# A change to a kernel

A Trainium2 kernel in raw Bass. Each change is traced through the code before it is run; then its result is given, and at the end why.

## The inputs

The reference program's inputs, by name, type and shape:

~~~text
x: float32 [4, 512, 512]
cond_2048: float32 [4, 512]
pos_BxS: int32 [4, 512]
mask_1x1xSxS_ff0: float32 [1, 1, 512, 512]
L0_cond_Wqkv: float32 [1536, 512]
L0_cond_q_bias: float32 [512]
L0_cond_v_bias: float32 [512]
L0_cond_scale_mul_log: float32 [1, 16, 1, 1]
L0_cond_Wproj: float32 [512, 512]
L0_cond_bproj: float32 [512]
L0_cond_Wada: float32 [3072, 512]
L0_cond_bada: float32 [3072]
L0_cond_Wfc1: float32 [2048, 512]
L0_cond_bfc1: float32 [2048]
L0_cond_Wfc2: float32 [512, 2048]
L0_cond_bfc2: float32 [512]
L1_cond_W_ada: float32 [1024, 512]
L1_cond_b_ada: float32 [1024]
L1_cond_Wq: float32 [512, 512]
L1_cond_Wkd: float32 [128, 512]
L1_cond_Wku: float32 [128, 128]
L1_cond_Wvu: float32 [128, 128]
L1_cond_Wo: float32 [512, 512]
L2_cond_ln1_w: float32 [512]
L2_cond_ln1_tw: float32 [512, 512]
L2_cond_ln2_w: float32 [512]
L2_cond_ln2_tw: float32 [512, 512]
L2_cond_Wq: float32 [512, 512]
L2_cond_Wk: float32 [64, 512]
L2_cond_Wv: float32 [64, 512]
L2_cond_Wo: float32 [512, 512]
L2_cond_Wg: float32 [2048, 512]
L2_cond_Wu: float32 [2048, 512]
L2_cond_Wd: float32 [512, 2048]
L3_cond_W1: float32 [8, 64, 256]
L3_cond_b1: float32 [8, 256]
L3_cond_W2: float32 [8, 256, 64]
L3_cond_b2: float32 [8, 64]
L3_cond_emb_W: float32 [512, 1024]
L3_cond_emb_b: float32 [1024]
L3_cond_ln_g: float32 [512]
L3_cond_ln_b: float32 [512]
L3_cond_out_W: float32 [512, 512]
L3_cond_out_b: float32 [512]
~~~

## The kernel

This version passes the check below. Parts that the changes do not touch are left out, as marked.

~~~python
from contextlib import ExitStack
import numpy as np
import concourse.bass as bass
from concourse import mybir
F32 = mybir.dt.float32
F32R = mybir.dt.float32r
I32 = mybir.dt.int32
ALU = mybir.AluOpType
ACT = mybir.ActivationFunctionType
AX = mybir.AxisListType
P = 128
B, T, C = 4, 512, 512
NT = T // P
NK = C // P
HID = 2048
BLK = 256
BIG = 3.0e38
COLS = 32
KB = 1024
ROOM = 72 * KB
(L0_SCALE1, L0_SHIFT1, L0_SCALE2, L0_SHIFT2, L1_SCALE, L1_SHIFT, L2_SCALE1, L2_SCALE2,
 L3_SCALE, L3_SHIFT) = range(10)
NMOD = 10
MOD_COND = (0, 1, 2, 3, 8, 9)
def f32(ap):
    return ap.bitcast(F32)
class Scope:
    def __init__(self, nc, ctx, tag):
        self.nc, self.ctx, self.tag, self.sems = nc, ctx, tag, []
    def sb(self, name, shape, dt=F32):
        return self.ctx.enter_context(self.nc.sbuf_tensor(f"{self.tag}_{name}", shape, dt))
    def room(self, R, name, shape, offset, dt=F32):
        return self.at(name, shape, dt, R.W0 + offset)
    def at(self, name, shape, dt, offset):
        return self.nc.alloc_sbuf_tensor_at(f"{self.tag}_{name}", shape, dt, offset=offset)
    def ps(self, name, shape, dt=F32):
        return self.ctx.enter_context(self.nc.psum_tensor(f"{self.tag}_{name}", shape, dt))
# ... lines 38 to 49 stand in the diff
    v.tensor_scalar(y.bitcast(I32), it, -1.0, float(magic), ALU.mult, ALU.add)
    v.drain()
def rsqrt_newton(v, y, x, a, it):
    v.tensor_tensor(a, y, y, ALU.mult)
    v.drain()
    v.scalar_tensor_tensor(a, a, -0.5, x, ALU.mult, ALU.mult)
    v.drain()
    v.scalar_tensor_tensor(y, a, 1.5, y, ALU.add, ALU.mult)
    v.drain()
def rsqrt_steps(v, *tiles):
    rsqrt_guess(v, *tiles)
    for _ in range(3):
        rsqrt_newton(v, *tiles)
def passes(hi_l, lo_l, hi_r, lo_r):
    return ((hi_l, hi_r), (hi_l, lo_r), (lo_l, hi_r))
def bcast_rows(ap, n=P):
    return bass.AP(ap.tensor, ap.offset, [[0, n]] + list(ap.ap))
def modulation_products(pe, rows, g, w, ps):
    src = rows[:, 0 if g in MOD_COND else 1]
    for k in range(NK):
        mm = pe.matmul(ps[k * COLS:(k + 1) * COLS, 0:C], src[:, k, :], w[:, k, :], start=True, stop=True)
    return mm
def modulation_sums(pe, pick, rows, ps):
    for m in range(NK):
        mm = pe.matmul(ps[:, m * B:(m + 1) * B], rows[:, m * P:(m + 1) * P], pick[:], start=True, stop=True)
    return mm
def variances(v, x, mv, eps, rms):
    if rms:
        v.tensor_tensor(x, mv[:, :, 0], mv[:, :, 0], ALU.mult)
        v.drain()
        v.scalar_tensor_tensor(x, x, eps, mv[:, :, 1], ALU.add, ALU.add)
    else:
        v.tensor_scalar_add(x, mv[:, :, 1], eps)
    v.drain()
def inverse_deviations(v, R, i, first, last, eps, rms):
    part = slice(first, last)
    tiles = (R.rs4[:, 1, part], R.rs4[:, 0, part], R.rs4[:, 2, part], R.rs4[:, 3, part].bitcast(I32))
    if i == 0:
        v.drain()
        for n in range(first, last):
            v.bn_aggr(R.mv[:, n, :], R.st6[:, n, :])
        v.drain()
    if i == 1:
        variances(v, R.rs4[:, 0, part], R.mv[:, part], eps, rms)
        rsqrt_guess(v, *tiles)
    if i in (2, 3, 4):
        rsqrt_newton(v, *tiles)
def padded_rows(pool, R, c32, c32_zero, c32_done):
    pool.memset(c32[:], 0.0).then_inc(c32_zero, 1)
    pool.wait_ge(c32_zero, 1)
    pool.tensor_copy(c32[:, 0, :, 0:B], R.sc[:])
    pool.tensor_copy(c32[:, 1, :, 0:B], R.cT[:]).then_inc(c32_done, 1)
def modulation_bias(v, R, g, ps):
    raw = ps[:, 0:NK * B].rearrange("p (m b) -> p m b", b=B)
    bias = R.mb[:, g, :, None].to_broadcast([P, NK, B])
    if g in (L0_SCALE1, L0_SCALE2, L1_SCALE, L3_SCALE):
        return v.scalar_tensor_tensor(R.M[:, g], raw, 1.0, bias, ALU.add, ALU.add)
    if g in (L2_SCALE1, L2_SCALE2):
        return v.scalar_tensor_tensor(R.M[:, g], raw, 1.0, bias, ALU.add, ALU.mult)
    return v.tensor_tensor(R.M[:, g], raw, bias, ALU.add)
GW = NK * 3 * P
QKV_AT = 4 * GW
def condition(nc, R, D, weights):
    with ExitStack() as ctx:
        S = Scope(nc, ctx, "cond")
        NL0, NW = 4, 3
        groups = list(range(NL0)) + [NMOD, NMOD + 1]
        RING = 4
        wh, wl = weights
        w = S.sb("w", [P, RING, NK, C])
        stage = S.sb("stage", [P, NW, GW])
        arow = S.sb("arow", [B, 2, C])
        brow = S.sb("brow", [B, 2, C])
        grow = S.room(R, "grow", [B, 4, C], 24 * KB)
        rows = S.sb("rows", [P, 2, C])
        pick = S.sb("pick", [P, B])
        c32 = S.sb("c32", [P, 1, NK, COLS])
        xn = S.room(R, "xn", [P, NT, C], 56 * KB)
# ... lines 128 to 148 left out
        with nc.Block() as block:
# ... lines 150 to 254 left out
            def _(v):
# ... lines 256 to 265 left out
                for i in range(5):
                    inverse_deviations(v, R, i, 0, NT, L0.eps, L0.rms)
# ... lines 268 to 302 left out
class Attn:
    def __init__(self, tag, D, NG, nk, eps, rms, scale, chunks_by_tile, masked, rope, gamma):
        self.tag, self.D, self.NG, self.nk, self.eps, self.rms = tag, D, NG, nk, eps, rms
# ... lines 306 to 323 left out
class Next:
    def __init__(self, eps, rms, scale_g, shift_g, weights, tiles, nm):
        self.eps, self.rms, self.scale_g, self.shift_g = eps, rms, scale_g, shift_g
# ... lines 327 to 333 left out
def attention(nc, R, D, L, scale_g, shift_g, nxt, fetched=()):
# ... lines 335 to 337 left out
    HD = L.D
# ... lines 339 to 348 left out
    is0, is1, is2 = L is L0, L is L1, L is L2
    NS = 2 if is2 else 3
# ... lines 351 to 353 left out
    with ExitStack() as ctx:
        S = Scope(nc, ctx, L.tag)
# ... lines 356 to 375 left out
        raw = S.room(R, "raw", [P, NT, NR, QKW], 16 * KB) if is2 else S.sb("raw", [P, NT, NR, QKW])
        if not is0:
            rawv = S.sb("rawv", [P, NT, VALL])
        SL = 2 if is0 else 4
# ... lines 380 to 387 left out
        PT = S.sb("PT", [P, 4, T]) if is2 else S.room(R, "PT", [P, 4, T], tail_at)
# ... lines 389 to 393 left out
        nmin = S.sb("nmin", [P, NP])
        ssum = S.sb("ssum", [P, NP])
        rinv = S.sb("rinv", [P, NP])
        if is2:
            stage, = fetched
        elif is1:
            stage = prob[:, 0:8].rearrange("p s t -> p (s t)").rearrange("p (r w) -> p r w", w=WCH)
        NM = nxt.nm
        if NM:
            pre_stage, pre_wh, pre_wl = nxt.tiles
            pre_hi = S.sem("pre_hi")
        else:
            pre_stage, = nxt.tiles
        pre_in = S.sem("pre_in")
        if L.masked:
            mask = S.sb("mask", [P, NT, L.width[-1]])
        beat = S.sb("beat", [P, NP])
        if is0:
            qb = S.sb("qb", [P, C])
            G = S.sb("G", [P, C])
            bG = S.sb("bG", [P, C])
            nrm = S.sb("nrm", [P, 4, 4 * 8])
            sq = xn[:].rearrange("p r c -> p (r c)").rearrange("p (t w) -> p t w", w=QKW)
        if L.rope:
            NTAB = NT if is1 else B * NT
            cosF = S.sb("cosF", [P, NTAB, HD])
            sinS = S.sb("sinS", [P, NTAB, HD]) if is1 else S.room(R, "sinS", [P, NTAB, HD], 68 * KB)
            rot = S.sb("rot", [P, NT, QKW]) if is1 else S.room(R, "rot", [P, NT, QKW], 44 * KB)
        if is1:
            ckh = S.sb("ckh", [P, T], F32R)
            ckl = S.sb("ckl", [P, T], F32R)
            farh = S.sb("farh", [P, 3, FAR], F32R)
            farl = S.sb("farl", [P, 3, FAR], F32R)
            farv = S.sb("farv", [P, 3, P])
            VF = S.sb("VF", [P, VS, 3, L.VW])
            wmod = S.room(R, "wmod", [P, 2, NK, C], 0)
            shift = S.sb("shift", [P, NK, B])
            wmod_in = [S.sem(f"wmod_in{i}") for i in range(2)]
            rows = S.room(R, "rows", [P, C], tail_at + 16 * KB)
            pick = S.sb("pick", [P, B])
            c32 = S.sb("c32", [P, 2, NK, COLS])
            c32_zero, c32_done = S.sem("c32_zero"), S.sem("c32_done")
            mod_mm, mod_done, mod_rows, mod_sum = (S.sem(n) for n in ("mod_mm", "mod_done", "mod_rows", "mod_sum"))
            GROUPS = (L2_SCALE1, L2_SCALE2, L3_SCALE, L3_SHIFT)
        psS = [S.ps(f"psS{i}", [P, 512]) for i in range(NS)]
        psT = [S.ps(f"psT{i}", [P, 512]) for i in range(2)]
        psO = [S.ps(f"psO{i}", [P, 512]) for i in range(NO)]
        psA = [S.ps(f"psA{i}", [P, 512]) for i in range(2)]
        w_in = [S.sem("w_in0"), S.sem("w_in1")]
        w_hi, w_lo, small_in = (S.sem(n) for n in ("w_hi", "w_lo", "small_in"))
        if is0:
            mask_in = S.sem("mask_in")
        xn_done, lnT_done, hf_done, hT_done = (S.sem(n) for n in ("xn_done", "lnT_done", "hf_done", "hT_done"))
        proj_done, raw_done, st_done, kst_done = (S.sem(n) for n in ("proj_done", "raw_done", "st_done", "kst_done"))
        qT_mm, kT_mm, qT_done, kT_done = (S.sem(n) for n in ("qT_mm", "kT_mm", "qT_done", "kT_done"))
        s_done, min_done, exp_done, rinv_done, p_done = (
            S.sem(n) for n in ("s_done", "min_done", "exp_done", "rinv_done", "p_done"))
        pT_mm, pT_done, pv_done, oh_done, ol_done = (
            S.sem(n) for n in ("pT_mm", "pT_done", "pv_done", "oh_done", "ol_done"))
        out_mm, out_done, g_in, xg_done = (S.sem(n) for n in ("out_mm", "out_done", "g_in", "xg_done"))
        ck_mm, ckh_done, ckl_done, v_mm, v_done = (
            S.sem(n) for n in ("ck_mm", "ckh_done", "ckl_done", "v_mm", "v_done"))
        chunks = split_chunks(WCOLS)
        WQ = C if is1 else 640
        EARLY = -(-o_wo // WCH)
        STACK_AT = (10, 11, 13, 14) if is0 else (10, 12, 13, 14)
        usual = {2: 0, 4: 1, 6: 2, 9: 3}
        PROJ_AT = {(0, s): 2 * NT + t for s, t in usual.items()}
        PROJ_AT.update({(NG - 1, s): 2 * NT + t for s, t in usual.items()})
        PROJ_AT.update({(NG - 2, 10): 2 * NT, (NG - 2, 11): 2 * NT + 1, (NG - 1, 0): NT + 2, (NG - 1, 1): NT + 3})
        V_AT = (7, 8)
        MOD_AT = (20, 22, 36, 38)
        OUT_AT = (9, 10, 11, 20) if is0 else (12, 13, 14, 15)
        NRAW = NT if is0 else NT + 3 if is1 else NT + 2
        NSMALL = 1 if is0 else 4 if is1 else 2
        PRE = 0 if is1 else NT
        FETCHED = 2 if is2 else 0
# ... lines 471 to 479 stand in the diff
            return n - (NG - 2) * GS - NORM0
        def s_bank(n):
            n = n % NTILE
            return NS - 2 if n == NTILE - 1 and NTILE % NS else n % NS
        def since(n):
            return next(d for d in range(1, NTILE) if s_bank(n - d) == s_bank(n))
        def w3(w, off, n, k):
            return w[:, off + k * n:off + (k + 1) * n]
        def jobs(n, first, more):
            hg, s = divmod(n, GS)
            todo = []
            if hg < NG:
                if is0:
                    g, x = divmod(PROJ_AT.get((hg if hg >= NG - 2 else 0, s), -1), NT)
                    if g >= 0 and (more or hg + g < NG):
                        todo.append(("proj", hg + g, x))
                if is0 and (more or hg + 1 < NG) and s in V_AT:
                    todo.append(("v", hg + 1, V_AT.index(s)))
                if not is0 and more and hg == NG - 1:
                    if 0 <= s - PROJ0 < NT:
                        todo.append(("proj", NG, s - PROJ0))
                    if 0 <= s - PROJ0 - NT < 2:
                        todo.append(("kv", NG, s - PROJ0 - NT))
                    if is1 and s - PROJ0 - NT == 2:
                        todo.append(("far", NG, 0))
            if is1 and first and n in MOD_AT:
                todo.append(("mod", 0, MOD_AT.index(n)))
            if is1 and first and n - 2 in MOD_AT:
                todo.append(("sum", 0, MOD_AT.index(n - 2)))
            if norm_step(n, more) in NORM_T:
                todo.append(("norm", 0, NORM_T.index(norm_step(n, more))))
            if more and is1 and hg == NG - 2 and s == NORM0 + NT + 2:
                todo.append(("ck", 0, 0))
            if not first and n in OUT_AT or n - NTILE in OUT_AT:
                todo.append(("out", 0, OUT_AT.index(n % NTILE)))
            if hg < NG and (more or hg < NG - 1):
                if not is0 and s == GS - 5:
                    todo += [("k", hg + 1, i) for i in range(L.nks)]
                if s >= GS - 4:
                    todo.append(("q", hg + 1, s - (GS - 4)))
                    if is0:
                        todo.append(("k", hg + 1, s - (GS - 4)))
            return todo
        START = (([] if PRE else [("norm", 0, t) for t in range(NT)]) + [("proj", 0, t) for t in range(NT)]
                 + ([("ck", 0, 0)] if is1 else [])
                 + ([("v", 0, 0), ("v", 0, 1)] + [("proj", 1, t) for t in range(NT)] if is0 else
                    [("kv", 0, 0), ("kv", 0, 1)] + ([("far", 0, 0)] if is1 else []))
                 + ([] if is0 else [("k", 0, i) for i in range(L.nks)]))
        for j in range(4):
            START += [("q", 0, j), ("k", 0, j)] if is0 else [("q", 0, j)]
        def banked(first, more, last):
            n_, out = 0, []
            for n in range(NTILE + (OUT_AT[-1] + 2 if last else 0)):
                out.append([(job, (n_ + i) % 2) for i, job in enumerate(jobs(n, first, more))])
                n_ += len(out[-1])
            return out
        def steps(first, more):
            before = [] if first else [((kind, hg - NG, x), i) for (kind, hg, x), i in banked(first, True, False)[-1]]
            for n, todo in enumerate(banked(first, more, not more)):
                m = n - LAG
                yield n, todo, before, None if (first and m < 0) or m > NTILE + CL else m
                before = todo
        with nc.Block() as block:
            @block.sync
            def _(sp):
                if is0:
                    sp.dma_start(qb[:], bcast_rows(D["q_bias"])).then_inc(small_in, 16)
                    sp.dma_start(mask[:], D["attn_bias"].rearrange("(t p) k -> p t k", p=P)).then_inc(mask_in, 16)
                elif is1:
                    sp.dma_start(mask[:], D["sparse_mask"].rearrange("(t p) k -> p t k", p=P)).then_inc(small_in, 16)
                    sp.dma_start(cosF[:], D["l1_cos"]).then_inc(small_in, 16)
                    sp.dma_start(sinS[:], D["l1_sin"]).then_inc(small_in, 16)
                    sp.dma_start(pick[:], D["pick"]).then_inc(small_in, 16)
                else:
                    sp.wait_ge(R.tab_out, 32)
                    sp.dma_start(sinS[:], D["l2_sin"]).then_inc(small_in, 16)
                    sp.dma_start(cosF[:], D["l2_cos"]).then_inc(small_in, 16)
# ... lines 557 to 586 left out
                else:
                    if is2:
# ... lines 589 to 785 left out
            def _(act):
                def norm_evacuate(bn, t, ps):
                    act.wait_ge(lnT_done, NT * bn - PRE + (t + 1))
                    for k in range(NK):
                        bias = R.zero[:] if (nxt.rms if beyond(bn) else L.rms) else mod[:, 1, k:k + 1]
# ... lines 791 to 793 left out
                def raw_copy(b, hg, t, ps, start):
# ... lines 795 to 804 left out
                    else:
                        act.activation(raw[:, t, :, 0:QW], ps[:].rearrange("p (g w) -> p g w", w=QW), ACT.Copy,
                                       scale=0.125 if is2 else 1.0).then_inc(raw_done, 1)
# ... lines 808 to 880 left out
                def exps(b, n):
                    w = L.width[n // 4 % NT]
                    act.wait_ge(min_done, b * NTILE + (n + 1))
                    src = prob[:, n % NP, :]
                    act.activation(prob[:, n % NP, 0:w], src[:, 0:w], ACT.Exp, bias=nmin[:, n % NP:n % NP + 1],
                                   scale=-1.0,
                                   accum_out=ssum[:, n % NP:n % NP + 1]).then_inc(exp_done, 1)
                def pT_copy(b, m, first):
                    u, j = divmod(m, 4)
                    w = P * L.parts[u % NT]
                    if is0 and first and m == 0:
                        act.wait_ge(R.tab_out, 32)
                    act.wait_ge(pT_mm, b * NTILE + (m + 1))
                    if not (first and u == 0):
                        act.wait_ge(pv_done, b * U + u)
                    act.activation(PT[:, j, 0:w], psT[m % 2][:, 0:w], ACT.Copy).then_inc(pT_done, 1)
                def o_copy(b, hg):
                    act.wait_ge(pv_done, b * U + (hg + 1) * NT)
                    for o in range(NO):
                        k = hg % NG * NO + o
                        bias = R.vb[:, k:k + 1] if is0 else R.zero[:]
                        act.activation(oTh[:, k, :], psO[o][:], ACT.Identity, bias=bias).then_inc(oh_done, 1)
                def batch(b, first, more):
                    for n, _, todo, m in steps(first, more):
                        copy = m is not None and m - CL < NTILE and not (first and m < CL)
                        if copy and (m - CL) % 4 > 0:
                            pT_copy(b, m - CL, first)
                        if n < NTILE:
                            exps(b, n)
                        if copy and (m - CL) % 4 == 0:
                            pT_copy(b, m - CL, first)
                        if is0 and first and 0 <= n - PIECE_AT < NPIECES:
                            o, w, i, at = PIECES[n - PIECE_AT]
                            act.wait_ge(w_in[i], 16)
                            if o == QKV_AT:
                                act.wait_ge(R.rows_out, 16)
                            act.activation(wh[:, o:o + w], late[i][:, at:at + w], ACT.Copy).then_inc(w_hi, 1)
                        if is0 and first and n == GS + LAG + 1:
                            act.wait_ge(w_lo, NPIECES)
                        if n % GS == LAG + 1 and n <= NTILE + LAG + 1 and not (first and n == LAG + 1):
                            o_copy(b, n // GS - 1)
                        for job, i in todo:
                            run(job, i, b, b + 1)
                        if not is0 and n % GS == VCP and (n // GS < NG - 1 or more and n // GS == NG - 1):
                            v_copy(b, n // GS + 1)
                def split_hi(some):
                    for i in some:
                        o, n = chunks[i]
                        if i >= FETCHED:
                            act.wait_ge(w_in[i % 2], 16 * ((i - FETCHED) // 2 + 1))
                        act.activation(wh[:, o:o + n], stage[:, i % 2, 0:n], ACT.Copy).then_inc(w_hi, 1)
                if not is0:
                    split_hi(range(EARLY) if is2 else [0])
                for n, job in enumerate(START):
                    if n == 2 and EARLY > 1 and is1:
                        split_hi([1])
                    if n == NT and not is0:
                        split_hi(range(min(EARLY, 2), len(chunks)))
                    run(job, n % 2, 0, 0, True)
                if not is0:
                    v_copy(0, 0)
                batch(0, True, True)
                with act.Fori(1, B - 1) as b:
                    batch(b, False, True)
                batch(B - 1, False, False)
                if NM:
                    act.wait_ge(pre_in, 16)
                    if is2:
                        act.wait_ge(proj_done, NRAW * B)
                        act.wait_ge(st_done, 4 * NG * B)
                    for m in range(NM):
                        act.activation(pre_wh[:, 0, m, :], pre_stage[:, 0, m, :], ACT.Copy).then_inc(pre_hi, 1)
            @block.vector
            def _(v):
                def rows_of(b):
                    return 0 if beyond(b) else b * NT
                def tile_stats(n):
# ... lines 958 to 966 stand in the diff
                    at = 0 if beyond(b) else b
                    v.tensor_copy(rows_by[:, 0, :], R.rs4[:, 1, bass.ds(at * NT, NT)])
                    if not rms:
                        v.tensor_copy(rows_by[:, 1, :], R.mv[:, bass.ds(at * NT, NT), 0])
                    v.tensor_copy(mod[:, 0, :], R.M[:, gain, :, bass.ds(at, 1)].rearrange("p k o -> p (k o)"))
                    if not rms:
                        v.tensor_copy(mod[:, 1, :], R.M[:, bias, :, bass.ds(at, 1)].rearrange("p k o -> p (k o)"))
                    v.drain()
                def rows_of(b):
                    return 0 if beyond(b) else b * NT
                def norm_rows(b, t):
                    if nxt.rms if beyond(b) else L.rms:
                        v.tensor_scalar_mul(xn[:, t % XS, :], R.X[:, rows_of(b) + t, :],
                                            rows_by[:, 0, t:t + 1]).then_inc(xn_done, 1)
                    else:
                        v.tensor_scalar(xn[:, t % XS, :], R.X[:, rows_of(b) + t, :], rows_by[:, 1, t:t + 1],
                                        rows_by[:, 0, t:t + 1], ALU.subtract, ALU.mult).then_inc(xn_done, 1)
                def norm_split(b, t, start=False):
                    tok = slice(t * P, (t + 1) * P)
                    hf = xn[:, t % XS, :].rearrange("p (k q) -> p k q", q=P)
                    if is0 and t == 0 and not start:
                        v.wait_ge(v_mm, 2 * NG * b)
                    v.wait_ge(hf_done, NT * b - PRE + (t + 1))
                    v.tensor_copy(hTh[:, :, tok], hf)
                    v.drain()
                    v.tensor_tensor(hTl[:, :, tok], hf, f32(hTh[:, :, tok]), ALU.subtract).then_inc(hT_done, 1)
                    v.drain()
                def head_view(ap, c0, n):
                    return ap[:, :, c0:c0 + n * HD].rearrange("p t (j d) -> p t j d", d=HD)
                def of_group(hg):
                    return raw[:, :, hg % NR, :]
                def qk_bias(b, hg):
                    w_hg = hg % NG
                    v.wait_ge(raw_done, NT * (b * NG + hg + 1))
                    x = of_group(hg)
                    v.tensor_tensor(x[:, :, 0:QW], x[:, :, 0:QW],
                                    qb[:, None, w_hg * P:(w_hg + 1) * P].to_broadcast([P, NT, P]), ALU.add)
                def qk_squares(hg):
                    v.drain()
                    x = of_group(hg)
                    v.tensor_tensor(sq, x, x, ALU.mult)
                if is0:
                    qk_tiles = (nrm[:, 1, :], nrm[:, 0, :], nrm[:, 2, :], nrm[:, 3, :].bitcast(I32))
                def qk_norms():
                    v.drain()
                    v.tensor_reduce(nrm[:, 0, :].rearrange("p (t j) -> p t j", j=8),
                                    sq.rearrange("p t (j d) -> p t j d", d=HD), AX.X, ALU.add)
                    v.drain()
                    v.tensor_scalar_max(nrm[:, 0, :], nrm[:, 0, :], 1e-24)
                    v.drain()
                def qk_factors(hg):
                    rsqrt_newton(v, *qk_tiles)
                    w_hg = hg % NG
                    r4 = nrm[:, 1, :].rearrange("p (t j) -> p t j", j=8)
                    v.tensor_tensor(r4[:, :, 0:4], r4[:, :, 0:4],
                                    R.smB[:, None, 4 * w_hg:4 * w_hg + 4].to_broadcast([P, NT, 4]), ALU.mult)
                def qk_scale(hg):
                    v.drain()
                    heads = head_view(of_group(hg), 0, 8)
                    r4 = nrm[:, 1, :].rearrange("p (t j) -> p t j", j=8)
                    v.tensor_tensor(heads, heads, r4[:, :, :, None].to_broadcast([P, NT, 8, HD]), ALU.mult)
                    v.drain()
                nh, h2 = QKW // HD, HD // 2
                def over_heads(b, hg, tb, c0, n):
                    bn = b + (1 if hg == NG else 0)
                    tab = slice(0, NT) if is1 else bass.ds(bn * NT, NT)
                    return tb[:, tab, c0:c0 + n][:, :, None, :].to_broadcast([P, NT, nh, n])
                def rope_half(b, hg, i):
                    if i == 0:
                        v.wait_ge(raw_done, NRAW * (b + hg // NG) + NT + 2)
                    x4, r4 = head_view(of_group(hg), 0, nh), head_view(rot, 0, nh)
                    to, src = slice(i * h2, (i + 1) * h2), slice((1 - i) * h2, (2 - i) * h2)
                    v.tensor_tensor(r4[:, :, :, to], x4[:, :, :, src], over_heads(b, hg, sinS, i * h2, h2), ALU.mult)
                def rope_cosines(b, hg, t0=0, n=NT):
                    v.drain()
                    x4 = head_view(of_group(hg), 0, nh)[:, t0:t0 + n]
                    bn = b + (1 if hg == NG else 0)
# ... lines 1044 to 1050 left out
                def stack_head(b, hg, j, start=False):
# ... lines 1052 to 1054 left out
                    if is0:
                        src = of_group(hg).rearrange("p t (s j d) -> p t s j d", s=2, d=HD)[:, :, :, j, :]
                        part = stack[:, :, j % SL].rearrange("p t s (a d) -> p t (s a) d", d=HD)
                        v.tensor_copy(part[:, :, 0:4:3, :], src)
                        v.tensor_copy(part[:, :, 2:5:2, :], src)
                        v.drain()
                        v.tensor_tensor(part[:, :, 1:6:4, :], src, f32(part[:, :, 0:4:3, :]),
                                        ALU.subtract).then_inc(st_done, 1)
                    else:
                        src = of_group(hg)[:, :, j * HD:(j + 1) * HD]
                        part = stack[:, :, j % SL, 0, :]
                        v.tensor_copy(part[:, :, 0:HD], src)
                        if is1:
                            v.tensor_copy(part[:, :, 2 * HD:3 * HD], src)
                        v.drain()
                        v.tensor_tensor(part[:, :, HD:2 * HD], src, f32(part[:, :, 0:HD]),
                                        ALU.subtract).then_inc(st_done, 1)
                def stack_k(b, hg, start=False):
                    g = b * NG + hg
                    if not start:
                        v.wait_ge(kT_mm, L.nks * g)
                    src = of_group(hg)[:, :, QW:QKW]
                    hi, lo = ([(0, 0), (0, 1)], [(0, 2)]) if is1 else ([(0, 0), (1, 1)], [(0, 1), (1, 0)])
                    for i, part in hi:
                        v.tensor_copy(kst[:, :, i, part * HD:(part + 1) * HD], src)
                    v.drain()
                    for i, part in lo:
                        op = v.tensor_tensor(kst[:, :, i, part * HD:(part + 1) * HD], src,
                                             f32(kst[:, :, 0, 0:HD]), ALU.subtract)
                    op.then_inc(kst_done, 1)
                def run(job, i, b, bn, bo):
                    kind, hg, x = job
                    g = b * NG + hg
                    if kind == "sum":
                        v.wait_ge(mod_sum, x + 1)
                        modulation_bias(v, R, GROUPS[x], psA[i]).then_inc(mod_done, 1)
                        if GROUPS[x] == L3_SHIFT:
                            gain, bias = (R.gb[:, n, :, None].to_broadcast([P, NK, B]) for n in range(2))
                            v.drain()
                            v.tensor_tensor(shift[:], R.M[:, L3_SCALE], bias, ALU.mult)
                            v.drain()
                            v.tensor_tensor(R.M[:, L3_SHIFT], R.M[:, L3_SHIFT], shift[:], ALU.add)
                            v.tensor_tensor(R.M[:, L3_SCALE], R.M[:, L3_SCALE], gain, ALU.mult)
                    elif kind == "ck":
                        v.wait_ge(ckh_done, bn + 1)
                        far3 = psA[i][:, HALFB:HALFB + 3 * P].rearrange("p (q c) -> p q c", c=P)[:, :, 0:HALFB]
                        glob = psA[i][:, None, 0:NG_KEYS * HALFB:HALFB].to_broadcast([P, 3, NG_KEYS])
                        v.tensor_tensor(farl[:, :, 0:NG_KEYS], glob, f32(farh[:, :, 0:NG_KEYS]), ALU.subtract)
                        v.tensor_tensor(farl[:, :, NG_KEYS:FAR], far3, f32(farh[:, :, NG_KEYS:FAR]), ALU.subtract)
                        v.tensor_tensor(ckl[:], psA[i][:], f32(ckh[:]), ALU.subtract).then_inc(ckl_done, 1)
                    elif kind == "out":
                        residual(bo, x, psA[i])
                def minima(b, n, first):
                    qt = n // 4 % NT
                    w = L.width[qt]
                    v.wait_ge(s_done, b * NTILE + (n + 1))
                    if not (first and n < NP):
                        v.wait_ge(pT_mm, b * NTILE + (n - NP + 1))
                    other = mask[:, qt, 0:w] if L.masked else R.zero[:, 0:1].to_broadcast([P, w])
                    v.memset(beat[:, n % NP:n % NP + 1], 0.0)
                    v.tensor_tensor_reduce(prob[:, n % NP, 0:w], psS[s_bank(n)][:, 0:w], other,
                                           -L.scale, BIG, ALU.add, ALU.min,
                                           nmin[:, n % NP:n % NP + 1]).then_inc(min_done, 1)
                def inverse_sums(b, u):
                    v.wait_ge(exp_done, b * NTILE + (4 * u + 4))
                    s0 = 4 * u % NP
                    v.reciprocal(rinv[:, s0:s0 + 4], ssum[:, s0:s0 + 4]).then_inc(rinv_done, 1)
                def o_rest(b, hg):
                    for o in range(NO):
                        k = hg % NG * NO + o
                        v.wait_ge(oh_done, b * NG * NO + (hg * NO + o + 1))
                        bias = R.vb[:, k:k + 1] if is0 else R.zero[:]
                        v.scalar_tensor_tensor(oTl[:, k, :], psO[o][:], bias, f32(oTh[:, k, :]), ALU.add,
                                               ALU.subtract).then_inc(ol_done, 1)
                def residual(bo, t, ps):
                    v.wait_ge(out_mm, NT * bo + (t + 1))
                    x = R.X[:, bo * NT + t, :]
                    if is0:
                        if t == 0:
                            v.wait_ge(xg_done, bo + 1)
                        v.tensor_tensor(xn[:, t % XS, :], ps[:], G[:], ALU.mult)
                        v.drain()
                        v.tensor_tensor(x, x, xn[:, t % XS, :], ALU.add).then_inc(out_done, 1)
                    else:
                        v.tensor_tensor(x, ps[:], x, ALU.add).then_inc(out_done, 1)
                def prepare(b, s, hg):
                    if is0:
                        p = s - (2 if hg == NG else 0)
                        if p == 1:
                            qk_bias(b, hg)
                        if p == 2:
# ... lines 1146 to 1159 stand in the diff
                            rope_half(b, hg, s - 1)
                        if s in (3, 4):
                            rope_cosines(b, hg, 2 * (s - 3), 2)
                        if s in (5, 6):
                            rope_add(hg, 2 * (s - 5), 2)
                        if s == 7:
                            stack_k(b, hg)
                    elif is2:
                        if s == 6:
                            rope_half(b, hg, 0)
                            rope_half(b, hg, 1)
                        if s == 7:
                            rope_cosines(b, hg)
                        if s == 9:
                            rope_add(hg)
                        if s == 10:
                            stack_k(b, hg)
                    else:
                        first_half, second_half, cos, add = (6, 7, 8, 9) if hg == NG else (1, 3, 5, 7)
                        if s == first_half:
                            rope_half(b, hg, 0)
                        if s == second_half:
                            rope_half(b, hg, 1)
                        if s == cos:
                            rope_cosines(b, hg)
                        if s == add:
                            rope_add(hg)
                        if s == 10:
                            stack_k(b, hg)
                    if s in (STACK_AT):
                        stack_head(b, hg, STACK_AT.index(s))
                def batch(b, first, more):
                    for n, _, todo, m in steps(first, more):
                        hg, s = divmod(n, GS)
                        if n < NTILE:
                            minima(b, n, first)
                        if n % 4 == 0 and n <= NTILE and not (first and n == 0):
                            inverse_sums(b, n // 4 - 1)
                        if hg < NG and (more or hg < NG - 1):
                            prepare(b, s, hg + 1)
                        if is0 and first and 0 <= n - PIECE_AT - 1 < NPIECES:
                            o, w, i, at = PIECES[n - PIECE_AT - 1]
                            v.wait_ge(w_hi, n - PIECE_AT)
                            v.tensor_tensor(wl[:, o:o + w], late[i][:, at:at + w], f32(wh[:, o:o + w]),
                                            ALU.subtract).then_inc(w_lo, 1)
                        if is0 and first and n == FIRST_AT:
                            v.wait_ge(R.x_in, 16 * (B - 1))
                        if first:
                            statistics(n - FIRST_AT, FIRST_TILE, B * NT, L.eps, L.rms)
# ... lines 1209 to 1215 stand in the diff
                        if x + 1 in NORM_T:
                            norm_rows(bn, NORM_T.index(x + 1))
                        if s == LAG + 2 and n <= NTILE + LAG + 2 and not (first and n == LAG + 2):
                            o_rest(b, hg - 1)
                        if NM and n == NTILE + LAG + 2:
                            for m in range(NM):
                                v.wait_ge(pre_hi, m + 1)
                                v.tensor_tensor(pre_wl[:, 0, m, :], pre_stage[:, 0, m, :], f32(pre_wh[:, 0, m, :]),
                                                ALU.subtract)
                        for job, i in todo:
                            run(job, i, b, b + 1, b - 1 if n <= NTILE else b)
                    v.drain()
                if is0:
                    v.wait_ge(small_in, 16 * NSMALL)
                if is1:
                    v.wait_ge(small_in, 16 * NSMALL)
                    for t in range(NT):
                        tile_stats(t)
                    for i in range(5):
                        inverse_deviations(v, R, i, 0, NT, L.eps, L.rms)
                    norm_factors(0)
                    norm_rows(0, 0)
                    norm_rows(0, 1)
                def split_lo(some):
                    for i in some:
                        o, n = chunks[i]
                        v.wait_ge(w_hi, i + 1)
                        v.tensor_tensor(wl[:, o:o + n], stage[:, i % 2, 0:n], f32(wh[:, o:o + n]),
                                        ALU.subtract).then_inc(w_lo, 1)
                if is2:
                    split_lo(range(len(chunks)))
                    v.wait_ge(small_in, 16 * NSMALL)
                elif is1:
                    split_lo([0])
                    for n in range(NT):
                        if n == 2 and EARLY > 1:
                            split_lo([1])
                        norm_split(0, n, True)
                        if n + 2 < NT:
                            norm_rows(0, n + 2)
                    split_lo(range(min(EARLY, 2), len(chunks)))
                banks = {job: n % 2 for n, job in enumerate(START)}
                if is1:
                    run(("ck", 0, 0), banks[("ck", 0, 0)], 0, 0, 0)
                if is0:
                    qk_bias(0, 0)
                    qk_squares(0)
                    qk_norms()
                    rsqrt_guess(v, *qk_tiles)
                    rsqrt_newton(v, *qk_tiles)
                    rsqrt_newton(v, *qk_tiles)
                    qk_factors(0)
                    qk_scale(0)
                else:
                    rope_half(0, 0, 0)
                    rope_half(0, 0, 1)
                    rope_cosines(0, 0)
                    rope_add(0)
                    stack_k(0, 0, True)
                    for i in range(L.nks):
                        run(("k", 0, i), banks[("k", 0, i)], 0, 0, 0)
                for j in range(4):
                    stack_head(0, 0, j, True)
                    if is0:
                        run(("k", 0, j), banks[("k", 0, j)], 0, 0, 0)
                if is0:
                    v.wait_ge(mask_in, 16)
                batch(0, True, True)
                with v.Fori(1, B - 1) as b:
                    batch(b, False, True)
                batch(B - 1, False, False)
            @block.gpsimd
            def _(pool):
                if is1:
                    padded_rows(pool, R, c32, c32_zero, c32_done)
                def batch(b):
                    for u in range(U):
# ... lines 1293 to 1337 left out
def mlp(nc, R, D, tag, swiglu, eps, scale_g, shift_g, weights):
# ... lines 1339 to 1342 left out
    with ExitStack() as ctx:
        S = Scope(nc, ctx, tag)
# ... lines 1345 to 1379 left out
        with nc.Block() as block:
# ... lines 1381 to 1539 left out
            def _(v):
# ... lines 1541 to 1545 left out
                def norm_scales():
# ... lines 1547 to 1550 left out
                    variances(v, rs4[:, 0, late], mv[:, late], eps, swiglu)
# ... lines 1552 to 1658 left out
def experts(nc, R, D):
# ... lines 1660 to 1666 left out
    with ExitStack() as ctx:
        S = Scope(nc, ctx, "l3")
# ... lines 1669 to 1700 left out
        def shared(first, last):
            seq = [] if first else [("z", k) for k in range(NK)]
            for e in range(HALF, E):
                seq += [] if first else [("o", e - HALF)]
                seq += [] if last else [("x", i) for i in X_AT.get(e, ())]
# ... lines 1706 to 1708 left out
        with nc.Block() as block:
# ... lines 1710 to 1724 left out
            def _(pe):
# ... lines 1726 to 1782 left out
                def batch(b, first, last, par):
                    banks = shared(first, last)
                    ring[:] = [(xT_done, b * E + (E - 1)), (xT_done, b * E + E)]
                    for e in range(E):
                        if e + 1 < E:
                            up(b, e + 1, par)
                        elif not last:
# ... lines 1790 to 1793 left out
                        if e >= HALF:
                            if not first:
                                out_projection(b - 1, e - HALF, banks["o", e - HALF])
                            if not last:
                                if e == min(X_AT):
                                    pe.wait_ge(xs_done, NT * (b + 2))
                                for i in X_AT.get(e, ()):
# ... lines 1801 to 1818 left out
            def _(act):
# ... lines 1820 to 1844 left out
                def batch(b, first, last, par):
                    banks = shared(first, last)
                    for e in range(E):
                        if e + 1 < E:
                            hidden(b, e + 1, first)
                        elif not last:
# ... lines 1851 to 1858 left out
                        if not last:
                            for i in X_AT.get(e, ()):
# ... lines 1861 to 1874 left out
            def _(v):
# ... lines 1876 to 1922 left out
                def batch(b, first, last):
                    banks = shared(first, last)
                    for e in range(E):
                        if e + 1 < E:
                            hidden_hi(b, e + 1, first)
                        elif not last:
# ... lines 1929 to 1938 left out
                        if 1 <= e <= NT and not last:
# ... lines 1940 to 1975 left out
        R = Scope(nc, ctx, "res")
        R.X = R.sb("X", [P, B * NT, C])
        R.ident = R.sb("ident", [P, P])
        R.identr = R.sb("identr", [P, P], F32R)
        R.M = R.sb("M", [P, NMOD, NK, B])
        R.cT = R.sb("cT", [P, NK, B])
        R.sc = R.sb("sc", [P, NK, B])
        R.mb = R.sb("mb", [P, NMOD, NK])
        R.gb = R.sb("gb", [P, 2, NK])
        R.smB = R.sb("smB", [P, 16])
        R.vb = R.sb("vb", [P, NK])
        R.zero = R.sb("zero", [P, 1])
        R.hTh = R.sb("hTh", [P, NK, T], F32R)
        R.hTl = R.sb("hTl", [P, NK, T], F32R)
        R.st6 = R.sb("st6", [P, B * NT, 6])
        R.mv = R.sb("mv", [P, B * NT, 2])
        R.rs4 = R.sb("rs4", [P, 4, B * NT])
        R.sb("W", [P, ROOM // 4])
        R.W0 = nc.sbuf_base - ROOM
        R.x_in, R.tab_out, R.rows_out = (R.sem(n) for n in ("x_in", "tab_out", "rows_out"))
# ... lines 1996 to 2091 left out
~~~

## The check

Each version is built for the chip and then run in the instruction-level simulator with its race detector on. The run must end, and the outputs must be finite and agree with the reference within bounds. A version can fail by a data race, a semaphore race, a deadlock, NaN or inf, wrong values, a read of memory that it has not written, or a refusal by the build. The simulator fills memory that was never written with NaN and refuses most reads of bytes that still belong to an earlier tile.

## Change 1, to the kernel above

~~~diff
--- before.py
+++ after.py
@@ -38,12 +38,16 @@
     def sem(self, name):
         self.sems.append(self.ctx.enter_context(self.nc.semaphore(f"{self.tag}_{name}")))
         return self.sems[-1]
+    def runs(self):
+        nums = sorted(s.num for s in self.sems)
+        firsts = [n for n in nums if n - 1 not in nums]
+        return [(n, next(m for m in range(n, nums[-1] + 2) if m not in nums)) for n in firsts]
     def close(self):
         with self.nc.Block() as block:
             @block.sync
             def _(sp):
-                for s in self.sems:
-                    sp.sem_clear(s)
+                for first, after in self.runs():
+                    sp.sem_clear(range(first, after))
 def rsqrt_guess(v, y, x, a, it, magic=0x5F3759DF):
     v.tensor_scalar(it, x.bitcast(I32), 1, None, ALU.logical_shift_right)
     v.drain()
@@ -471,9 +475,10 @@
         PIECES = [(3 * GW + o, GW // 2, 0, o) for o in (0, GW // 2)] + [(QKV_AT + o, C, 1, o) for o in range(0, NK * C, C)]
         PIECE_AT, NPIECES = 4, len(PIECES) if is0 else len(chunks)
         FIRST_TILE = (B - 1) * NT if is2 else NT
-        FIRST_AT = NT * NT + 1 if is2 else 2
+        FIRST_AT = NT * NT + 2 if is2 else 2
         LAST_TILE = (B - 1) * NT
-        LAST_AT = 12 if is0 else 10 if is1 else 9
+        LAST_AT = 14 if is0 else 10 if is1 else 6
+        SMALL_AT = {0: (0,), 1: (1,), 4: (2,), 5: (3, 4)}
         def norm_step(n, more):
             if is2 and not more:
                 return n - GS - 11
@@ -958,9 +963,11 @@
                     v.bn_stats(R.st6[:, n, :], R.X[:, n, :])
                 def statistics(i, first, last, eps, rms):
                     if 0 <= i < last - first:
+                        if is2:
+                            v.drain()
                         tile_stats(first + i)
-                    else:
-                        inverse_deviations(v, R, i - (last - first), first, last, eps, rms)
+                    for part in SMALL_AT.get(i - (last - first), ()):
+                        inverse_deviations(v, R, part, first, last, eps, rms)
                 def norm_factors(b):
                     rms, gain, bias = ((nxt.rms, nxt.scale_g, nxt.shift_g) if beyond(b) else
                                        (L.rms, scale_g, shift_g))
@@ -1146,14 +1153,13 @@
                             qk_squares(hg)
                         if p == 3:
                             qk_norms()
-                        if p == 4:
+                        if s == 6:
                             rsqrt_guess(v, *qk_tiles)
                             rsqrt_newton(v, *qk_tiles)
-                        if p == 5:
+                        if s == 7:
                             rsqrt_newton(v, *qk_tiles)
-                        if p == 6:
                             qk_factors(hg)
-                        if p == 7:
+                        if s == 9:
                             qk_scale(hg)
                     elif is2 and hg < NG:
                         if s in (1, 2):
@@ -1209,7 +1215,7 @@
                         if not more:
                             statistics(n - LAST_AT, 0, LAST_TILE, nxt.eps, nxt.rms)
                         bn, x = b + 1 if more else B, norm_step(n, more)
-                        if x == -2:
+                        if x == -1:
                             norm_factors(bn)
                         if x - 2 in NORM_T:
                             norm_split(bn, NORM_T.index(x - 2))
~~~

### Trace

1. Hunks, in order.
 a. `runs()` and `close`: one `sem_clear` per run of adjacent semaphore numbers, instead of one per semaphore.
 b. `FIRST_AT` for is2 goes 17 to 18. `LAST_AT` goes 12 to 14 for is0 and 9 to 6 for is2, and stays 10 for is1. New `SMALL_AT`.
 c. `statistics`: a drain before each is2 `tile_stats`; parts dispatched through `SMALL_AT`. Touches R.st6, R.mv, R.rs4.
 d. `prepare`, is0: guess, Newton, factors and scale move to s = 6, 7, 7, 9. Touches nrm and raw.
 e. `norm_factors` at x == -1 instead of -2. Touches rows_by and mod.

2. Does `runs()` cover exactly the scope's semaphores? Take nums 5,6,7,10. firsts = 5 and 10. From 5 the first absent number is 8; from 10, range(10, 12) gives 11. The ranges are [5,8) and [10,11): each member once, no foreign number. An empty list gives no firsts, so `nums[-1]` is never evaluated. The clears remain in the same SP block as before. Whether the builder takes a range argument is not printed; the form is all that remains open here.

3. Do all five parts still run once, in order? With count = last - first, offsets 0, 1, 4, 5 give parts 0, 1, 2, then 3 and 4. While 0 <= i < count the key i - count is negative, so nothing is looked up. Part 0 opens with `v.drain()` behind the last bn_stats and closes with another. Part 1 ends in the drain of `rsqrt_guess`. Each Newton step drains after every operation, so 3 and 4 back to back read settled data. Total: one guess and three Newtons, as before.

4. Dates for is0. First batch: tiles 4..15 at n = 2..13, parts at 14, 15, 18, 19. Last batch: tiles 0..11 at n = 14..25, parts at 26, 27, 30, 31. NG is 4 here (16 head scales, four per group), so x = n - 32 - NORM0, and x == -1 falls at n = 31 + NORM0. Even for NORM0 = 0 the `statistics` call stands above `norm_factors` in the same iteration. First batch is finished at 19, well ahead.

5. Does bn_stats see finished X in is0's last batch? Residuals with bo = 2 write tiles 8, 9, 10, 11 at n = 9, 10, 11, 20. Their stats come at 22, 23, 24, 25. The Trainium skill's VectorE page warns that queue order alone does not make a same-engine read-after-write safe, so a wait or an explicit drain is needed. Tile 11: at n = 22, s = 6, hg = 1, `prepare` still runs (hg < NG-1), and `rsqrt_guess` drains. That is between 20 and 25. The other tiles have the drain inside a later residual. Ordered.

6. is1: stats of tiles 0..11 still at n = 10..21, residuals of tiles 8..11 at 12..15, stats of tile 8 at 18. Tile 11 is written at 15 and read at 21; `rope_cosines` at s = 5 (n = 21) opens with a drain and precedes statistics, and s = 1..5 hold no changed line. Parts are at 22, 23, 26, 27. In the first batch they are at 14, 15, 18, 19. oTh's `k = hg % NG * NO + o` must span NK = 4, and WQ = 512 with three HD parts in 128 rows fits HD = 32 and NG = 4, so factors are due at 31 + NORM0. Met.

7. is2, the tightest case. WQ = 640 and HD = 64 give NG = 2, NTILE = 32. Last batch: tiles 0..11 at n = 6..17. Residuals with bo = 2 write tile 8 at n = 12, 9 at 13, 10 at 14, 11 at 15, in `run` at the end of the iteration. Stats: tile 8 at 14, 9 at 15, 10 at 16, 11 at 17. Each is two iterations after its write. Is it ordered? The added `v.drain()` stands directly before `tile_stats(first + i)` and closes this. Tiles 0..7 were finished in earlier batches (bo = 0 at batch 1, bo = 1 at batch 2).

8. is2 parts in the last batch: 18, 19, 22, 23. `norm_step` returns n - 27, so x == -1 is n = 26. rs4 is ready at 23. Could overwriting rs4 and mv for tiles 0..11 hurt a running norm? Batch 3's factors were copied into rows_by during batch 2, and `norm_rows` reads only rows_by. No.

9. is2, first batch: tiles 12..15 at 18..21, parts 22, 23, 26, 27, all below NTILE = 32, so they do run. Those rows are first needed by `norm_factors(3)` in batch 2. In batch 0 `norm_factors(1)` at n = NORM0 - 1 reads rs4 columns 4..7, a disjoint slice. The old code needed n = NORM0 - 2 to be reached, so the later date is reached also.

10. Does `norm_factors` at x == -1 still precede its readers? In that iteration the order is factors, `norm_split` if x - 2 in NORM_T, `norm_rows` if x + 1 in NORM_T. A first entry of 0 puts `norm_rows(bn, 0)` in the same iteration, after the `v.drain()` that ends `norm_factors`. ScalarE reads mod only after `lnT_done`, which hangs on `xn_done` incremented by norm_rows; the order is transitive. For the overwrite of mod, `norm_split` of the previous norm waited `hf_done`. NORM_T's values are left out; a first entry below 0 would be wrong, and nothing printed suggests it.

11. is0 `prepare`. For hg < NG: bias 1, squares 2, norms 3, guess 6, Newton plus factors 7, scale 9. For hg == NG p = s - 2: bias 3, squares 4, norms 5, then 6, 7, 9. Norms therefore come before the guess in both. Newton count: 1 at s = 6, 1 at s = 7, 1 inside `qk_factors`: three. `qk_factors` leaves its multiply undrained, and `qk_scale` opens with `v.drain()`. `qk_scale` ends in a drain, and `stack_head` starts at s = 10. Does sq, an alias of xn, live longer? Its write at p == 2 and its read at p == 3 are unmoved; the shifted steps touch only nrm, raw and R.smB. No semaphore is incremented in the moved steps, so no wait count shifts. raw's reuse depends on `raw_copy`'s wait, left out, but the stack steps that increment st_done stay where they were and remain after the scale.

12. Deadlock: VectorE gains no wait, and the moved work depends on nothing new. New operands: none with new shape or memory; R.mv, R.st6 and R.rs4 are addressed as before.

13. Weighing. No place yields a fault. The riskiest new access is bn_stats of tile 8 in is2's last batch at n = 14, two iterations after its residual add; the drain in `statistics` closes it. What remains is the range form of `sem_clear` and the unseen NORM_T. The forecast is that this version passes.

Verdict before the run: it passes the check (chance of passing: 88 in 100).

### Result

The version passed the check. It also gave the right result on a Trainium2 chip.

## Why change 1 passed

A near version failed with a data race:

~~~text
RaceCondition: Single-core race (core 0)
READ(res_X) without proper synchronization with prior op WRITE(res_X) which is DVE instruction #3754, but this READ is only synchronized with DVE instructions through #3751.
Prior Instruction I-22165 : DVE TensorTensor wait:S[l2a_out_mm]>=10 out=[dt.float32@res_X_set+4608:[[8192, 128], [1, 512]]] in=[dt.float32@l2a_psA0_set:[[512, 128], [1, 512]], dt.float32@res_X_set+4608:[[8192, 128], [1, 512]]] op=AluOpType.add  update:S[l2a_out_done]++1
Current Instruction I-22170 : DVE BNStats out=[dt.float32@res_st6_set+54:[[96, 128], [1, 6]]] in=[dt.float32@res_X_set+4608:[[8192, 128], [1, 512]]] 
~~~

From that version to this one:

~~~diff
--- before.py
+++ after.py
@@ -964,4 +964,6 @@
                 def statistics(i, first, last, eps, rms):
                     if 0 <= i < last - first:
+                        if is2:
+                            v.drain()
                         tile_stats(first + i)
                     for part in SMALL_AT.get(i - (last - first), ()):
~~~

The tight place is the last batch of the is2 layer, where `LAST_AT` moves from 9 to 6. The Vector loop unpacks `for n, _, todo, m in steps(first, more)`, so it runs `before`, the previous iteration's jobs. With `OUT_AT` = (12, 13, 14, 15), the residual adds of tiles 8, 9, 10, 11 run at the end of n = 13, 14, 15, 16. Their `tile_stats` run at n = 14, 15, 16, 17, one iteration later.

The near version's message fits exactly: `l2a_out_mm` >= 10 is bo = 2, t = 1; X offset 4608 is 9*512 and st6 offset 54 is 9*6, both tile 9. Tile 8 was covered by the drain in `stack_head` at s = 14. At s = 15 no stack step runs, so nothing orders tile 9's add before its BNStats.

The added `if is2: v.drain()` stands directly before `tile_stats(first + i)` and orders every such pair. The deciding rule is in the message and in the skill's VectorE page: queue order does not make a same-engine read-after-write safe. In the old kernel tile 9 was read at n = 18; likely `inverse_sums` at n = 16, through `exp_done` and `min_done`, protected it.

The trace in hindsight. The forecast was right. Step 7 decided it, naming the residual-to-stats pair and the drain.

Step 7, "Each is two iterations after its write", is false: the adds run at n = 13, 14, 15, 16, one iteration before. Step 13 repeats "two iterations after its residual add" for tile 8; it is one.
Step 5, "at n = 9, 10, 11, 20", should be 10, 11, 12, 21; the drain at n = 22 still lies before the read at 25.
Step 6, "at 12..15", should be 13..16, and "written at 15" should be 16; the drain at 21 still serves.

The result settles the range form of `sem_clear`. Step 10 rested on the unprinted `NORM_T`; the pass settles that too.

To carry over. When statistics are moved earlier on the Vector queue, date each producing write from the tuple field the loop really unpacks, and find a drain, or a semaphore wait that proves that write complete, between every write and its read, tile by tile.
